# A change to a kernel

A Trainium2 kernel in raw Bass. Each change is traced through the code before it is run; then its result is given, and at the end why.

## The inputs

From the reference program:

~~~python
kernel_name = 'mk_early_fusion_d4_tok_img256_r4_1fc1f6'
~~~

The reference program's inputs, by name, type and shape:

~~~text
x: float32 [8, 3, 96, 96]
txt: float32 [8, 128, 64]
L0_tok_W: float32 [64, 768]
L0_tok_b: float32 [64]
L0_attn_in_proj_w: float32 [256, 64]
L0_attn_in_proj_b: float32 [256]
L0_attn_conv_w: float32 [128, 4]
L0_attn_conv_b: float32 [128]
L0_attn_x_proj_w: float32 [48, 128]
L0_attn_dt_proj_w: float32 [128, 16]
L0_attn_dt_proj_b: float32 [128]
L0_attn_A_log: float32 [128, 16]
L0_attn_D_ssm: float32 [128]
L0_attn_out_proj_w: float32 [64, 128]
L0_attn_out_proj_b: float32 [64]
L0_attn_ln1_g: float32 [64]
L0_attn_ln1_b: float32 [64]
L0_attn_fc1_w: float32 [256, 64]
L0_attn_fc1_b: float32 [256]
L0_attn_fc2_w: float32 [64, 256]
L0_attn_fc2_b: float32 [64]
L0_attn_ln2_g: float32 [64]
L0_attn_ln2_b: float32 [64]
L0_ffn_W1: float32 [64, 256]
L0_ffn_b1: float32 [256]
L0_ffn_Wg: float32 [256, 8]
L0_ffn_bg: float32 [8]
L0_ffn_Wd: float32 [8, 256, 64]
L0_ffn_bd: float32 [8, 64]
L1_attn_Wks: float32 [8, 64, 32]
L1_attn_Wqs: float32 [8, 64, 32]
L1_attn_Wvs: float32 [8, 64, 64]
L1_attn_Wo: float32 [8, 64, 64]
L1_ffn_hl_w: float32 [4, 16, 64]
L1_ffn_hl_b: float32 [4, 16]
L1_ffn_wq: float32 [4, 4, 16, 16]
L1_ffn_wk: float32 [4, 16, 16]
L1_ffn_wv: float32 [4, 16, 16]
L1_ffn_gate_w: float32 [4, 4, 64]
L1_ffn_gate_b: float32 [4, 4]
L1_ffn_ln_g: float32 [16]
L1_ffn_ln_b: float32 [16]
L1_ffn_fc1_w: float32 [16, 16]
L1_ffn_fc1_b: float32 [16]
L1_ffn_fc2_w: float32 [16, 16]
L1_ffn_fc2_b: float32 [16]
L1_ffn_fnorm_g: float32 [16]
L1_ffn_fnorm_b: float32 [16]
L1_ffn_fgate_w: float32 [4, 64]
L2_attn_w_qkv: float32 [1536, 64]
L2_attn_w_out: float32 [64, 512]
L2_attn_b_out: float32 [64]
L2_ffn_ln1_w: float32 [64]
L2_ffn_ln2_w: float32 [64]
L2_ffn_wq: float32 [64, 64]
L2_ffn_wk: float32 [32, 64]
L2_ffn_wv: float32 [32, 64]
L2_ffn_wo: float32 [64, 64]
L2_ffn_router_w: float32 [8, 64]
L2_ffn_w1: float32 [8, 170, 64]
L2_ffn_w2: float32 [8, 64, 170]
L2_ffn_w3: float32 [8, 170, 64]
L3_attn_Wq: float32 [64, 512]
L3_attn_bq: float32 [512]
L3_attn_Wk: float32 [64, 512]
L3_attn_bk: float32 [512]
L3_attn_Wv: float32 [64, 512]
L3_attn_bv: float32 [512]
L3_attn_Wo: float32 [512, 64]
L3_attn_bo: float32 [64]
L3_ffn_gamma: float32 [64]
L3_ffn_beta: float32 [64]
L3_ffn_Wr: float32 [64, 8]
L3_ffn_br: float32 [8]
L3_ffn_W1: float32 [8, 64, 128]
L3_ffn_b1: float32 [8, 128]
L3_ffn_W2: float32 [8, 128, 64]
L3_ffn_b2: float32 [8, 64]
~~~

## The kernel

This version passes the check below. Parts that the changes do not touch are left out, as marked.

~~~python
import math
from contextlib import ExitStack
import numpy as np
import concourse.bass as bass
from concourse import mybir
F32 = mybir.dt.float32
BF16 = mybir.dt.bfloat16
I32 = mybir.dt.int32
U32 = mybir.dt.uint32
ALU = mybir.AluOpType
ACT = mybir.ActivationFunctionType
X = mybir.AxisListType.X
# ... lines 13 to 18 left out
TP = SEQ // 2
D = 64
# ... lines 21 to 32 left out
BANK = 512
# ... lines 34 to 88 left out
def allocate(nc, ctx, w):
    def sb(name, shape, dt=F32):
        return ctx.enter_context(nc.sbuf_tensor(name, shape, dt))
    w.banks = ctx.enter_context(nc.psum_tensor("banks", [128, 8, BANK], F32))
    w.psum = [w.banks[:, i, :] for i in range(8)]
# ... lines 94 to 179 left out
def begin(nc, ctx, d, w):
# ... lines 181 to 195 left out
    with ExitStack() as inner:
# ... lines 197 to 229 left out
        def _(pe):
            pe.wait_ge(embed_in, 16)
            pe.wait_ge(patches_in, 16 * (KC // 2))
            for c in reversed(range(KC)):
                last = pe.matmul(w.psum[0][0:D, 0:B * N_IMG], embed["tokT"][:, c, :], patches[:, c, :],
# ... lines 235 to 237 left out
            for b in range(B):
                last = pe.transpose(w.psum[1][0:N_IMG, b * D:(b + 1) * D], img_featT[:, b, :], w.ident[0:D, 0:D])
            last.then_inc(img_ps, 1)
        @block.vector
        def _(dve):
# ... lines 243 to 248 left out
            dve.tensor_scalar(img_featT[:, :, :], w.psum[0][0:D, 0:B * N_IMG].rearrange("p (b t) -> p b t", b=B),
# ... lines 250 to 261 left out
            for p in range(PASSES):
                dve.tensor_copy(w.hs[p][0:N_IMG, 0:2 * NB:2, :], w.psum[1][0:N_IMG, p * NB * D:(p + 1) * NB * D].rearrange(
# ... lines 264 to 277 left out
def fold(nc, w):
    with ExitStack() as ctx:
# ... lines 280 to 289 left out
        def _(pe):
            pe.wait_ge(w.late, LATE)
            for i, (vT, wo) in enumerate(((pairs["a1_WvT"], pairs["a1_Wo"]), (pairs["a3_WvT"], pairs["a3_Wo"]))):
                rows = vT.shape[2]
                for hd in range(8):
                    at = slice(64 * (hd % 2), 64 * (hd % 2) + 64)
                    last = pe.matmul(w.psum[2 * i + hd % 2][0:rows, hd // 2 * D:(hd // 2 + 1) * D], vT[at, hd // 2, :],
# ... lines 297 to 299 left out
        def _(act):
# ... lines 301 to 303 left out
            for i, (t, rows) in enumerate(((w.a1_Wvo, D), (w.a3_Wvo, D + 1))):
                act.wait_ge(vo_done, i + 1)
                for odd in range(2):
                    act.activation(t[0:rows, odd:8:2, :], w.psum[2 * i + odd][0:rows, 0:4 * D].rearrange(
# ... lines 308 to 332 left out
            wait_back(steps, dve, back)
            steps.did(dve.scalar_tensor_tensor(out=dst, in0=wide(sums, f), scalar=1.0 / f, in1=src,
                                               op0=ALU.mult, op1=ALU.subtract, reverse1=True))
    for src, dst, squares, sums in groups:
        if centre:
            wait_back(steps, dve, back)
        x = dst if centre else src
        steps.did(dve.tensor_tensor(squares, x, x, ALU.mult))
    for src, dst, squares, sums in groups:
        wait_back(steps, dve, back)
        steps.did(dve.tensor_reduce(sums, squares, X, ALU.add))
    for i, (src, dst, squares, sums) in enumerate(groups):
        wait_back(steps, dve, back - i)
        dve.tensor_scalar(sums, sums, 1.0 / f, eps, ALU.mult, ALU.add).then_inc(var_ready, 1)
    for i, (src, dst, squares, sums) in enumerate(groups):
        dve.wait_ge(rstd_ready, base + i + 1)
        ins = dve.tensor_tensor(dst, dst if centre else src, wide(sums, f), ALU.mult)
        if ready is None:
            steps.did(ins)
        else:
            ins.then_inc(ready, 1)
def roots(pool, w, all_sums, var_ready, rstd_ready, base):
    for i, sums in enumerate(all_sums):
        pool.wait_ge(var_ready, base + i + 1)
        half = w.neg_half[0:sums.shape[0], 0:sums.shape[1]]
        pool.tensor_tensor(sums, sums, half, ALU.pow).then_inc(rstd_ready, 1)
def tiles(t, g):
    return t[:, g * U:(g + 1) * U, :]
def keep_busy(pe, w, out, n):
    for _ in range(n):
        pe.matmul(out, w.sel_bc[:, 0:1].broadcast_to([96, out.shape[0]]), w.sel_bc[:, 0:1].broadcast_to([96, out.shape[1]]),
                  start=True, stop=True)
def turn_tokens(pe, w, bank, src):
    f = src.shape[2]
    for u in range(U):
        last = pe.transpose(w.psum[bank][0:f, u * TP:(u + 1) * TP], src[:, u, :], w.ident[0:TP, 0:TP])
    return last
def mamba(nc, d, w):
    QG = NST
    Q = QG * GROUPS
    with ExitStack() as ctx:
        def sb(name, shape, dt=F32):
            return ctx.enter_context(nc.sbuf_tensor(f"mamba_{w.p}_{name}", shape, dt))
        sems = []
        def sem(name):
            sems.append(ctx.enter_context(nc.semaphore(f"mamba_{w.p}_{name}")))
            return sems[-1]
        NT = GROUPS * U
        squares = sb("squares", [TP, NT, D])
        sums = sb("sums", [TP, NT])
        xi_pad = sb("xi_pad", [DI, GROUPS, G, DCONV - 1 + SEQ])
        conv = sb("conv", [DI, GROUPS, G, SEQ])
        xi = sb("xi", [DI, GROUPS, COLS])
        gate = sb("gate", [DI, GROUPS, COLS])
        dt_low = sb("dt_low", [DTR, GROUPS, COLS])
        expo = sb("expo", [DI, GROUPS, COLS])
        rest = sb("rest", [DI, GROUPS, COLS])
        dt = sb("dt", [DI, GROUPS, COLS])
        dtx = sb("dtx", [DI, GROUPS, COLS])
        bc_parts = sb("bc_parts", [96, GROUPS, COLS], BF16)
# ... lines 393 to 414 left out
        ps = w.psum
        B_BANK, C_BANK, DECAY_BANK = 2, 4, 6
        FC1_BANKS, FC2_BANKS, TURN_BANKS = ((2, 3), (0, 7)), (5, 4), (4, 6)
        def bank(first, q):
            return ps[first + q % 2][:, 0:COLS]
        @block.gpsimd
        def _(pool):
            pool.memset(xi_pad[:, :, :, 0:DCONV - 1], 0.0).then_inc(zero_ready, 1)
            pool.wait_ge(zero_ready, 1)
            def root(i, g):
                roots(pool, w, [sums[:, g * U:(g + 1) * U]], var_ready, rstd_ready, i * GROUPS + g)
            root(0, 0)
            root(0, 1)
            for q in range(Q):
                g = q // QG
                pool.wait_ge(dtx_ready, g + 1)
                pool.wait_ge(b_ready, q + 1)
                if q >= 3:
                    pool.wait_ge(scanned, q - 2)
                pool.tensor_tensor(drive[:, q % 3, :], spread_b[:, q % 3, :], dtx[:, g, :], ALU.mult
                                   ).then_inc(drive_ready, 1)
                if q == QG + 11:
                    root(1, 0)
            root(1, 1)
            root(2, 0)
# ... lines 440 to 445 stand in the diff
            for g in range(GROUPS):
                pe.wait_ge(xT_ready, g + 1)
                for c in range(2):
                    pe.matmul(ps[2 + 2 * g + c][:, 0:COLS], w.inT[:, c * DI:(c + 1) * DI], w.xT[:, g, :],
                              start=True, stop=True).then_inc(xz_ps, 1)
            for g in range(GROUPS):
                pe.wait_ge(xi_ready, g + 1)
                pe.matmul(ps[6 + g][0:DTR, 0:COLS], w.xp_dtT[:, :], xi[:, g, :], start=True, stop=True)
                pe.matmul(ps[g][0:96, 0:COLS], w.xp_bcT[:, :, :].rearrange("p a b -> p (a b)"), xi[:, g, :],
                          start=True, stop=True).then_inc(bcd_ps, 1)
            for g in range(GROUPS):
                pe.wait_ge(low_ready, g + 1)
                pe.matmul(ps[6 + g][:, 0:COLS], w.dtT[:, :], dt_low[:, g, :], start=True, stop=True
                          ).then_inc(dt_ps, 1)
            def product_b(q):
                if q >= 2:
                    pe.wait_ge(b_ready, q - 1)
                pe.matmul(bank(B_BANK, q), w.sel_bc[:, q % QG:q % QG + 1].broadcast_to([96, 128]), bc_parts[:, q // QG, :],
                          start=True, stop=True).then_inc(b_ps, 1)
            def product_c(q):
                if q >= 2:
                    pe.wait_ge(prod_ready, q - 1)
                pe.matmul(bank(C_BANK, q), w.sel_bc[:, NST + q % QG:NST + q % QG + 1].broadcast_to([96, 128]), bc_parts[:, q // QG, :],
                          start=True, stop=True).then_inc(c_ps, 1)
# ... lines 470 to 746 left out
def combine(dve, w, steps, gates, prod, y_ps, y_read, summed, banks):
    NT = GROUPS * U
    for i in range(NT + 1):
        if i < NT:
# ... lines 751 to 753 left out
            dve.tensor_tensor(prod[:, i % 2, :, :], w.psum[banks[i % len(banks)]][0:TP, :].rearrange(
                "p (e n) -> p e n", e=8), wide(gates[:, i, :], D), ALU.mult).then_inc(y_read, 1)
        if i >= 1:
            dve.wait_ge(y_read, i)
            dve.tensor_reduce(w.xn[:, i - 1, :], prod[:, (i - 1) % 2, :, :].rearrange("p e n -> p n e"), X, ALU.add
                              ).then_inc(summed, 1)
    for g in range(GROUPS):
        dve.wait_ge(summed, (g + 1) * U)
        steps.did(dve.tensor_tensor(tiles(w.h, g), tiles(w.h, g), tiles(w.xn, g), ALU.add))
    steps.wait(dve)
def ffn0(nc, d, w):
    NT = GROUPS * U
    with ExitStack() as ctx:
        sb, sem, sems = layer_memory(nc, ctx, f"ffn0_{w.p}")
        squares, sums = sb("squares", [TP, NT, D]), sb("sums", [TP, NT])
        hid = sb("hid", [128, GROUPS, 2, COLS])
        best, code_max, total = sb("best", [TP, NT]), sb("code_max", [TP, NT]), sb("total", [TP, NT])
        z, code, hot, ex = (sb(n, [TP, NT, 8]) for n in ("z", "code", "hot", "ex"))
        prod = sb("prod", [TP, 2, 8, D])
        v_step = Steps(sem("v_step"))
        var_ready, rstd_ready, xn_ready, turned, xT_ready = sem("var", "rstd", "xn_ready", "turned", "xT_ready")
        h_ps, hid_ready, logit_ps, z_ready, ex_ready, y_ps, y_read, summed = sem(
            "h_ps", "hid_ready", "logit_ps", "z_ready", "ex_ready", "y_ps", "y_read", "summed")
        block = ctx.enter_context(nc.Block())
        ps = w.psum
        Y_BANKS = (4, 5, 6, 7)
        @block.gpsimd
        def _(pool):
# ... lines 782 to 787 stand in the diff
            for g in range(GROUPS):
                pe.wait_ge(xT_ready, g + 1)
                for c in range(2):
                    pe.matmul(ps[2 + 2 * g + c][:, 0:COLS], w.f0_W1[:, c * 128:(c + 1) * 128], w.xT[:, g, :],
                              start=True, stop=True).then_inc(h_ps, 1)
            for g in range(GROUPS):
                pe.wait_ge(hid_ready, 2 * g + 2)
                for u in range(U):
                    o = ps[g][0:TP, u * 8:(u + 1) * 8]
# ... lines 797 to 802 stand in the diff
                if i >= 4:
                    pe.wait_ge(y_read, i - 3)
                o = ps[Y_BANKS[i % 4]][0:TP, :]
                for c in range(2):
                    pe.matmul(o, hid[:, g, c, u * TP:(u + 1) * TP], w.f0_Wd[:, c, :, :].rearrange("p e n -> p (e n)"),
                              start=(c == 0), stop=False)
                pe.matmul(o, w.ones3[:, 0:TP], w.bias3[:, 0, :], start=False, stop=True
                          ).then_inc(y_ps, 1)
        @block.scalar
        def _(act):
            act.preload_act_table(ACT.Gelu)
            for g in range(GROUPS):
                act.wait_ge(turned, g + 1)
                act.activation(w.xT[0:D, g, :], ps[g][0:D, 0:COLS], ACT.Copy).then_inc(xT_ready, 1)
            for g in range(GROUPS):
                for c in range(2):
                    act.wait_ge(h_ps, 2 * g + c + 1)
                    act.activation(hid[:, g, c, :], ps[2 + 2 * g + c][:, 0:COLS], ACT.Gelu).then_inc(hid_ready, 1)
            for g in range(GROUPS):
                act.wait_ge(z_ready, g + 1)
                act.activation(tiles(ex, g), tiles(z, g), ACT.Exp).then_inc(ex_ready, 1)
        @block.vector
        def _(dve):
            normalize(dve, v_step, per_group(w.h, w.xn, squares, sums), 1e-5, var_ready, rstd_ready, 0, ready=xn_ready)
            for g in range(GROUPS):
# ... lines 828 to 849 left out
            for g in range(GROUPS):
                wait_back(v_step, dve, GROUPS - 1)
                v_step.did(dve.tensor_tensor(hots[g], hots[g], wide(total[:, g * U:(g + 1) * U], 8), ALU.mult))
            v_step.wait(dve)
            combine(dve, w, v_step, hot, prod, y_ps, y_read, summed, Y_BANKS)
        return sems
def ffn3(nc, d, w):
    NT = GROUPS * U
    with ExitStack() as ctx:
        sb, sem, sems = layer_memory(nc, ctx, f"ffn3_{w.p}")
        squares, sums = sb("squares", [TP, NT, D]), sb("sums", [TP, NT])
        hid = sb("hid", [128, 8, GROUPS, COLS])
        best, code_max, total = sb("best", [TP, NT]), sb("code_max", [TP, NT]), sb("total", [TP, NT])
        z, z2, code, hot, hot2, ex = (sb(n, [TP, NT, 8]) for n in ("z", "z2", "code", "hot", "hot2", "ex"))
        prod = sb("prod", [TP, 2, 8, D])
        v_step = Steps(sem("v_step"))
        var_ready, rstd_ready, xn_ready, turned, xT_ready = sem("var", "rstd", "xn_ready", "turned", "xT_ready")
        h_ps, hid_ready, logit_ps, z_ready, ex_ready, y_ps, y_read, summed = sem(
            "h_ps", "hid_ready", "logit_ps", "z_ready", "ex_ready", "y_ps", "y_read", "summed")
        block = ctx.enter_context(nc.Block())
        ps = w.psum
        Y_BANKS = (6, 7)
        @block.gpsimd
        def _(pool):
            for i in range(2):
# ... lines 875 to 880 stand in the diff
            for g in range(GROUPS):
                pe.wait_ge(xT_ready, g + 1)
                for u in range(U):
                    last = pe.matmul(ps[g][0:TP, u * 8:(u + 1) * 8], w.xT[:, g, u * TP:(u + 1) * TP], w.f3_Wr[:, :],
                                     start=True, stop=True)
                last.then_inc(logit_ps, 1)
            for q in range(8 * GROUPS):
                g, e = q // 8, q % 8
                if q >= 4:
                    pe.wait_ge(hid_ready, q - 3)
                pe.matmul(ps[2 + q % 4][:, 0:COLS], w.f3_W1[:, e, :], w.xT[:, g, :], start=True, stop=True
                          ).then_inc(h_ps, 1)
            for i in range(NT):
                g, u = i // U, i % U
                pe.wait_ge(hid_ready, 8 * g + 8)
                if i >= 2:
                    pe.wait_ge(y_read, i - 1)
                o = ps[Y_BANKS[i % 2]]
                pe.matmul(o[0:TP, :], w.ones3[:, 0:TP], w.bias3[:, 1, :], start=True, stop=False)
                for e in range(8):
                    last = pe.matmul(o[0:TP, e * D:(e + 1) * D], hid[:, e, g, u * TP:(u + 1) * TP], w.f3_W2[:, e, :],
                                     start=False, stop=(e == 7))
                last.then_inc(y_ps, 1)
        @block.scalar
        def _(act):
# ... lines 906 to 972 left out
        steps.did(dve.tensor_tensor(tiles(hot, g), tiles(hot, g), tiles(hot2, g), ALU.add))
def attn1(nc, d, w):
    NT, NB = GROUPS * U, G * GROUPS
    W3 = 3 * TP
    with ExitStack() as ctx:
        sb, sem, sems = layer_memory(nc, ctx, f"attn1_{w.p}")
        squares, sums = sb("squares", [TP, NT, D]), sb("sums", [TP, NT])
        below = sb("below", [128, 4, COLS])
        feat = sb("feat", [128, GROUPS, 4, COLS])
        vals = sb("vals", [TP, NT, 8, D + 1])
        probs = sb("probs", [TP, 2, 4, 2, W3])
        den = sb("den", [TP, 2, 8])
        prod = sb("prod", [TP, 2, 8, D])
        v_step = Steps(sem("v_step"))
        var_ready, rstd_ready, xn_ready, turned, xT_ready = sem("var", "rstd", "xn_ready", "turned", "xT_ready")
        kq_ps, below_ready, below_exp, feat_ready, v_ps, v_ready, ones_ready = sem(
            "kq_ps", "below_ready", "below_exp", "feat_ready", "v_ps", "v_ready", "ones_ready")
        s_ps, probs_ready, o_ps, o_read, summed = sem("s_ps", "probs_ready", "o_ps", "o_read", "summed")
        block = ctx.enter_context(nc.Block())
        ps = w.psum
        @block.gpsimd
        def _(pool):
            pool.memset(vals[:, :, :, D:D + 1], 1.0).then_inc(ones_ready, 1)
            pool.wait_ge(ones_ready, 1)
# ... lines 997 to 1002 stand in the diff
            for g in range(GROUPS):
                pe.wait_ge(xT_ready, g + 1)
                if g:
                    pe.wait_ge(feat_ready, 4 * g)
                for c in range(4):
                    wt = (w.a1_Wk, w.a1_Wq)[c // 2][:, 4 * (c % 2):4 * (c % 2) + 4, :]
                    pe.matmul(ps[2 + c][:, 0:COLS], wt.rearrange("p h k -> p (h k)"), w.xT[:, g, :],
                              start=True, stop=True).then_inc(kq_ps, 1)
                for u in range(U):
                    i = g * U + u
                    if i >= 2:
                        pe.wait_ge(v_ready, i - 1)
                    pe.matmul(ps[6 + i % 2][0:TP, :], w.xT[:, g, u * TP:(u + 1) * TP],
                              w.a1_Wvo[:, :, :].rearrange("p h n -> p (h n)"), start=True, stop=True).then_inc(v_ps, 1)
            def scores(b):
                g, at = b // G, (b % G) * SEQ
                if b:
                    pe.wait_ge(probs_ready, 4 * b)
                for c in range(2):
                    for r in range(4):
                        rows = slice(32 * r, 32 * r + 32)
                        k, q = feat[rows, g, c, at:at + SEQ], feat[rows, g, 2 + c, at:at + SEQ]
                        o = ps[r][0:TP, c * W3:(c + 1) * W3]
                        pe.matmul(o[:, 0:SEQ], k[:, 0:TP], q, start=True, stop=True)
# ... lines 1027 to 1032 left out
            keep_busy(pe, w, ps[4], 4)
            scores(0)
            keep_busy(pe, w, ps[4], 12)
            for b in range(NB):
# ... lines 1037 to 1039 left out
                for t in range(2):
                    if b:
                        pe.wait_ge(o_read, 2 * (b - 1) + t + 1)
                    for hd in range(8):
# ... lines 1044 to 1048 left out
                        if hd % 4 == 1:
                            keep_busy(pe, w, ps[4 + 2 * t + hd // 4][:, 272:BANK], 1)
# ... lines 1051 to 1072 left out
        def _(dve):
# ... lines 1074 to 1086 left out
            def finish(b):
# ... lines 1088 to 1095 left out
                for t in range(2):
# ... lines 1097 to 1101 left out
                    dve.tensor_tensor(prod[:, t, :, :].rearrange("p (c h) n -> p c h n", c=2), both[:, :, :, 0:D],
                                      scale, ALU.mult).then_inc(o_read, 1)
                for t in range(2):
                    dve.wait_ge(o_read, 2 * b + t + 1)
# ... lines 1106 to 1117 left out
def attn2(nc, d, w):
    NT, NB = GROUPS * U, G * GROUPS
    with ExitStack() as ctx:
        sb, sem, sems = layer_memory(nc, ctx, f"attn2_{w.p}")
        squares, sums = sb("squares", [TP, NT, D]), sb("sums", [TP, NT])
        kv_sq = sb("kv_sq", [TP, 2, 16, D])
        kv_var = sb("kv_var", [TP, 3, 16])
        scale = sb("scale", [TP, 3, 8])
        keys = sb("keys", [TP, NT, 512])
        vals = sb("vals", [TP, NT, 512])
        dots = sb("dots", [128, NB, 4, 128])
        dots_o = sb("dots_o", [128, NB, 4, D])
        v_step = Steps(sem("v_step"))
        var_ready, rstd_ready, xn_ready, turned, xT_ready = sem("var", "rstd", "xn_ready", "turned", "xT_ready")
        kv_ps, sq_ready, k_ready, kv_var_ready, root_ready, v_ready, kv_sum, kv_scaled = sem(
            "kv_ps", "sq_ready", "k_ready", "kv_var_ready", "root_ready", "v_ready", "kv_sum", "kv_scaled")
        zeroed, dots_ps, dots_ready, do_ps, do_ready, m_ps, m_ready, out_ps, out_read = sem(
            "zeroed", "dots_ps", "dots_ready", "do_ps", "do_ready", "m_ps", "m_ready", "out_ps", "out_read")
        block = ctx.enter_context(nc.Block())
        ps = w.psum
        BANKS = (6, 7, 4, 5)
        @block.gpsimd
        def _(pool):
            pool.memset(dots[:], 0.0).then_inc(zeroed, 1)
            pool.wait_ge(zeroed, 1)
            roots(pool, w, [s for s, in per_group(sums)], var_ready, rstd_ready, 0)
            for i in range(NT):
                pool.wait_ge(kv_scaled, i + 1)
                pool.tensor_tensor(scale[:, i % 3, :], scale[:, i % 3, :], w.neg_half[0:TP, 0:8], ALU.pow
# ... lines 1147 to 1152 stand in the diff
            for i in range(NT):
                g, u = i // U, i % U
                pe.wait_ge(xT_ready, g + 1)
                if i >= 3:
                    pe.wait_ge(k_ready, i - 2)
                    pe.wait_ge(v_ready, i - 2)
                for c, wt in enumerate((w.a2_kT, w.a2_vT)):
                    pe.matmul(ps[2 * (i % 3) + c][0:TP, :], w.xT[:, g, u * TP:(u + 1) * TP],
                              wt[:, :, :].rearrange("p h n -> p (h n)"), start=True, stop=True).then_inc(kv_ps, 1)
            for b in range(NB):
                pe.wait_ge(v_ready, 2 * b + 2)
                pe.wait_ge(k_ready, 2 * b + 2)
                for c in range(4):
                    at = slice(128 * c, 128 * c + 128)
                    for t in range(2):
                        last = pe.matmul(ps[BANKS[b]][:, at], vals[:, 2 * b + t, at], keys[:, 2 * b + t, at],
                                         start=(t == 0), stop=(t == 1))
                last.then_inc(dots_ps, 1)
            for b in range(NB):
                pe.wait_ge(dots_ready, b + 1)
                for c in range(4):
                    last = pe.matmul(ps[BANKS[b]][:, c * D:(c + 1) * D], dots[:, b, c, :], w.a2_woT[:, c, :],
                                     start=True, stop=True)
                last.then_inc(do_ps, 1)
# ... lines 1177 to 1245 left out
class Softmax:
    W3 = 3 * TP
    def __init__(self, w, halves, per, block_tiles, tile_of, at_of, slot_of, v_of, sem):
# ... lines 1249 to 1251 left out
        (self.zeroed, self.max_ps, self.max_ready, self.maxT_ps, self.shifted, self.s_ps, self.probs_ready, self.masked,
         self.o_ps, self.oT_ready, self.o_turned, self.o_read) = sem(
            "max_zeroed", "max_ps", "max_ready", "maxT_ps", "shifted", "s_ps", "probs_ready", "masked", "o_ps", "oT_ready",
            "o_turned", "o_read")
# ... lines 1256 to 1267 left out
    def pe_scores(self, pe, h, transposed):
        W3 = self.W3
        for k in range(2):
            tile, at = self.tile_of(h, k), self.at_of(h, k)
            for part in range(2):
                for r in range(4):
                    rows = slice(32 * r, 32 * r + 32)
                    q, key = self.qT[rows, tile, at:at + SEQ], self.kT[rows, tile, at:at + SEQ]
                    o = self.w.psum[self.s_bank(2 * h + r // 2) + r % 2][0:TP, k * W3:(k + 1) * W3]
# ... lines 1277 to 1286 left out
    def pe_maxima(self, pe):
        W3 = self.W3
        for h in range(self.halves):
# ... lines 1290 to 1292 left out
            for s in range(2):
                for j in range(2):
                    diagonal = self.w.psum[self.s_bank(2 * h + s) + j][0:TP, 0:2 * W3].rearrange(
# ... lines 1296 to 1302 left out
    def pe_turn_maxima(self, pe, blk):
# ... lines 1304 to 1306 left out
        for k in range(self.block_tiles):
            for i in range(4):
                last = pe.transpose(self.w.psum[6 + k][:, i * TP:(i + 1) * TP], self.maxima[:, blk % 2, k, i, :],
# ... lines 1310 to 1331 left out
    def dve_shift(self, dve, blk):
        dve.wait_ge(self.maxT_ps, blk + 1)
        for k in range(self.block_tiles):
            q = self.qT[:, blk * self.block_tiles + k, :]
            last = dve.tensor_tensor(q, q, self.w.psum[6 + k][:, 0:COLS], ALU.add)
# ... lines 1337 to 1350 left out
    def pe_values(self, pe, h):
# ... lines 1352 to 1354 left out
        if h >= 2:
            pe.wait_ge(self.o_read, h - 1)
        bank = self.w.psum[self.o_bank(h)]
# ... lines 1358 to 1368 left out
    def pe_turn_values(self, pe, h):
        pe.wait_ge(self.oT_ready, h + 1)
        for t in range(2):
            for s in range(2):
                at = 128 * (2 * t + s)
                last = pe.transpose(self.w.psum[self.o_bank(h)][0:TP, at:at + 128],
                                    self.oT[:, h % 2, s * SEQ + t * TP:s * SEQ + (t + 1) * TP], self.w.ident[:, :])
        last.then_inc(self.o_turned, 1)
    def act_weights(self, act):
        def copy_values(h):
# ... lines 1379 to 1381 left out
            act.activation(self.oT[:, h % 2, :], self.w.psum[self.o_bank(h)][:, 0:2 * SEQ], ACT.Copy
# ... lines 1383 to 1406 left out
def ffn1(nc, d, w):
    NT, NB = GROUPS * U, G * GROUPS
    R = U * 4
    with ExitStack() as ctx:
# ... lines 1411 to 1442 left out
        ps = w.psum
        def tok_ps(bank, n=D):
            return ps[bank][0:TP, 0:U * n].rearrange("p (u n) -> p u n", u=U)
        def rows4(t, g):
            return tiles(t, g).rearrange("p u (r n) -> p (u r) n", r=4)
        @block.gpsimd
        def _(pool):
            pool.memset(vals[:], 0.0).then_inc(ones_ready, 1)
            pool.wait_ge(ones_ready, 1)
            pool.memset(vals[:, :, :, 16:17], 1.0).then_inc(ones_ready, 1)
            pool.wait_ge(ones_ready, 2)
            pool.memset(sxT[D:128, :, :], 0.0).then_inc(sxT_zeroed, 1)
            pool.wait_ge(sxT_zeroed, 1)
            sm.pool_prepare(pool)
            roots(pool, w, [s for s, in per_group(sums)], var_ready, rstd_ready, 0)
            pool.wait_ge(nonzero_ready, 1)
            for h in range(2 * NB):
                for t in range(2):
                    i, n = 2 * batch_of(h) + t, 2 * pair_of(h)
                    pool.wait_ge(scaled, 2 * h + t + 1)
                    parts = ov[:, i, 64 * n:64 * n + 128].rearrange("p (n e k) -> p n e k", n=2, e=4)
                    nz = nonzero[:, i, 16 * n:16 * n + 32].rearrange("p (n k) -> p n k", n=2).unsqueeze(2).broadcast_to(
                        [TP, 2, 4, 16])
                    pool.tensor_tensor(parts, parts, nz, ALU.mult).then_inc(ov_ready, 1)
            for i in range(1, 3):
# ... lines 1468 to 1473 stand in the diff
            for g in range(GROUPS):
                pe.wait_ge(xT_ready, g + 1)
                pe.matmul(ps[2 + g][0:D, 0:COLS], w.f1_hlT[:, :], w.xT[:, g, :], start=True, stop=True)
                for u in range(U):
                    last = pe.matmul(ps[4 + g][0:TP, u * D:(u + 1) * D], w.xT[:, g, u * TP:(u + 1) * TP],
                                     w.f1_hlT[:, :], start=True, stop=True)
                last.then_inc(sx_ps, 1)
            pe.wait_ge(sxT_zeroed, 1)
            for g in range(GROUPS):
                pe.wait_ge(sxT_ready, g + 1)
                if g:
                    pe.wait_ge(v_ready, g)
                for u in range(U):
                    last = pe.matmul(ps[7][0:TP, u * D:(u + 1) * D], sxT[:, g, u * TP:(u + 1) * TP], w.f1_vT[:, :],
                                     start=True, stop=True)
                last.then_inc(v_ps, 1)
            pe.wait_ge(sxT_ready, GROUPS)
            for i in range(4 * GROUPS):
                g, n = i // 4, i % 4
                for wt, bank, copied, done in ((w.f1_qT, i % 2, q_ready, q_ps), (w.f1_kT, 2 + i % 2, k_ready, k_ps)):
                    if i >= 2:
                        pe.wait_ge(copied, i - 1)
                    pe.matmul(ps[bank][:, 0:COLS], wt[:, n, :], sxT[:, g, :], start=True, stop=True).then_inc(done, 1)
            pe.wait_ge(q_ready, 4 * GROUPS)
# ... lines 1498 to 1562 left out
        def _(dve):
# ... lines 1564 to 1576 left out
            def finish(h):
# ... lines 1578 to 1588 left out
                dve.sem_inc(sm.o_read, 1)
# ... lines 1590 to 1678 left out
def ffn2(nc, d, w):
    NT, NC = GROUPS * U, len(CHUNKS2)
    with ExitStack() as ctx:
# ... lines 1682 to 1701 left out
            "ones_ready", "qk_ps", "rope_read", "qk_ready", "v_ps", "v_ready", "att_ps")
        h_ps, silu_ready, hh_ready, logit_ps, z_ready, ex_ready, y_ps = sem(
            "h_ps", "silu_ready", "hh_ready", "logit_ps", "z_ready", "ex_ready", "y_ps")
        gate3_zeroed, gate3_ready, gate_turned, gateT_ready, gate_ps, gated = sem(
            "gate3_zeroed", "gate3_ready", "gate_turned", "gateT_ready", "gate_ps", "gated")
        yT_ready, y_turned, x2_ready = sem("yT_ready", "y_turned", "x2_ready")
        sm = Softmax(w, GROUPS, 1, 1, lambda h, k: h, lambda h, k: k * SEQ, lambda h, k: (0, 2 * k),
                     lambda h, t, j, k: vals[:, h * U + 2 * k + t, j, :], sem)
        sm.memory(sb, GROUPS)
        block = ctx.enter_context(nc.Block())
        ps = w.psum
        H_BANKS = (2, 4, 6)
        def tok_ps(bank, n=D):
            return ps[bank][0:TP, 0:U * n].rearrange("p (u n) -> p u n", u=U)
        @block.gpsimd
        def _(pool):
            pool.memset(vals[:], 0.0).then_inc(ones_ready, 1)
            pool.wait_ge(ones_ready, 1)
            pool.memset(vals[:, :, :, 16:17], 1.0).then_inc(ones_ready, 1)
            pool.wait_ge(ones_ready, 2)
            pool.memset(gate3[:], 0.0).then_inc(gate3_zeroed, 1)
            pool.wait_ge(gate3_zeroed, 1)
            sm.pool_prepare(pool)
            for i in range(3):
# ... lines 1726 to 1731 stand in the diff
                    turn_tokens(pe, w, 6 + g, tiles(src, g)).then_inc(turned, 1)
            turn(0, rn)
            for g in range(GROUPS):
                pe.wait_ge(xT_ready, g + 1)
                for j in range(2):
                    if g:
                        pe.wait_ge(rope_read, 2 * (g - 1) + j + 1)
                    for c in range(2):
                        last = pe.matmul(ps[2 * j + c][:, 0:COLS], w.f2_qkT[:, j, c, :], w.xT[:, g, :],
                                         start=True, stop=True)
                    last.then_inc(qk_ps, 1)
                for u in range(U):
                    last = pe.matmul(ps[4 + g][0:TP, u * 32:(u + 1) * 32], w.xT[:, g, u * TP:(u + 1) * TP], w.f2_vT[:, :],
                                     start=True, stop=True)
                last.then_inc(v_ps, 1)
            pe.wait_ge(rope_read, 2 * GROUPS)
            pe.wait_ge(qk_ready, 2 * GROUPS)
            pe.wait_ge(v_ready, GROUPS)
            sm.pe_maxima(pe)
            sm.pe_weights(pe)
            for g in range(GROUPS):
                pe.wait_ge(sm.o_read, g + 1)
                for u in range(U):
                    last = pe.transpose(ps[6 + g][0:D, u * TP:(u + 1) * TP], heads[:, g, u % 2, u // 2, :],
                                        w.ident[0:TP, 0:TP])
                last.then_inc(turned, 1)
            for g in range(GROUPS):
                pe.wait_ge(xT_ready, GROUPS + g + 1)
                for u in range(U):
# ... lines 1761 to 1766 stand in the diff
            for g in range(GROUPS):
                pe.wait_ge(xT_ready, 2 * GROUPS + g + 1)
                pe.wait_ge(x2_ready, g + 1)
                for u in range(U):
                    last = pe.matmul(ps[g][0:TP, u * 8:(u + 1) * 8], x2T[:, g, u * TP:(u + 1) * TP],
                                     w.f2_routerT[:, :], start=True, stop=True)
                last.then_inc(logit_ps, 1)
            for q in range(NC * GROUPS):
                g, c = q // NC, q % NC
                if q >= 3:
                    pe.wait_ge(silu_ready, q - 2)
                    pe.wait_ge(hh_ready, q - 2)
                for i in range(2):
                    half = slice(i * D, (i + 1) * D)
                    last = pe.matmul(ps[H_BANKS[q % 3] + i][0:CHUNKS2[c], 0:COLS],
                                     w.f2_w13[half, 128 * c:128 * c + CHUNKS2[c]], x2T[half, g, :],
                                     start=True, stop=True)
                last.then_inc(h_ps, 1)
            for g in range(GROUPS):
# ... lines 1786 to 1791 stand in the diff
                    pe.wait_ge(gated, q - 3)
                pe.matmul(ps[2 + q % 4][0:CHUNKS2[c], 0:COLS], w.sel_expert[:, 128 * c:128 * c + CHUNKS2[c]],
                          gateT[:, g, :], start=True, stop=True).then_inc(gate_ps, 1)
            pe.wait_ge(gateT_ready, GROUPS)
            for q in range(4):
                gate(q)
            for c, rows in enumerate(CHUNKS2):
                pe.wait_ge(gated, GROUPS * (c + 1))
                for g in range(GROUPS):
                    last = pe.matmul(ps[6][g * D:(g + 1) * D, 0:COLS], w.f2_w2T[0:rows, c, :], hh[0:rows, c, g, :],
                                     start=(c == 0), stop=(c == NC - 1))
                for q in range(GROUPS * (c + 2), min(GROUPS * (c + 3), GROUPS * NC)):
                    gate(q)
            last.then_inc(y_ps, 1)
            pe.wait_ge(yT_ready, 1)
            for u in range(U):
                last = pe.transpose(ps[7][0:TP, u * 128:(u + 1) * 128], yT[:, u * TP:(u + 1) * TP], w.ident[:, :])
            last.then_inc(y_turned, 1)
        @block.scalar
        def _(act):
            def turn(i):
                for g in range(GROUPS):
                    act.wait_ge(turned, i * GROUPS + g + 1)
                    act.activation(w.xT[0:D, g, :], ps[6 + g][0:D, 0:COLS], ACT.Copy).then_inc(xT_ready, 1)
# ... lines 1816 to 1841 left out
        def _(dve):
# ... lines 1843 to 1861 left out
            def finish(g):
# ... lines 1863 to 1871 left out
                dve.sem_inc(sm.o_read, 1)
# ... lines 1873 to 1948 left out
def attn3(nc, d, w):
    NT = GROUPS * U
    STEPS = 2 * U
    ALL = GROUPS * STEPS
# ... lines 1953 to 1957 left out
    with ExitStack() as ctx:
# ... lines 1959 to 1974 left out
        s_ps, mag_ready, third_ready, less_ready, floor_ready, kept_ready, filtered, peak_ready, shift_ready = sem(
            "s_ps", "mag_ready", "third_ready", "less_ready", "floor_ready", "kept_ready", "filtered", "peak_ready",
            "shift_ready")
        exp_ready, recip_ready, z_ready, turns_ready, rest_ready, square_ready, damp_ready = sem(
            "exp_ready", "recip_ready", "z_ready", "turns_ready", "rest_ready", "square_ready", "damp_ready")
        sin_ready, cos_ready, prod_ready, sum_ready, a_ready, aT_ps, aT_ready, used, o_read = sem(
            "sin_ready", "cos_ready", "prod_ready", "sum_ready", "a_ready", "aT_ps", "aT_ready", "used", "o_read")
        block = ctx.enter_context(nc.Block())
        ps = w.psum
        def scores_of(j):
            b = 2 * (j % 2)
            return w.banks[0:TP, b:b + 2, 0:2 * SEQ].rearrange("p a (c n) -> p a c n", c=2)
        def q_bank(i):
            return 4 if i >= 4 or i % 2 else 2
        def flat(t, j):
            return t[:, j, :, :, :].rearrange("p a c n -> p (a c n)")
        @block.gpsimd
        def _(pool):
            pool.memset(half_pi[:, :], HALF_PI).then_inc(const_ready, 1)
            pool.wait_ge(const_ready, 1)
            pool.memset(minus_half[:, :], -0.5).then_inc(const_ready, 1)
            pool.wait_ge(const_ready, 2)
            pool.memset(minus_one[:, :], -1.0).then_inc(const_ready, 1)
            pool.wait_ge(const_ready, 3)
# ... lines 1999 to 2004 stand in the diff
            def queries_keys(i):
                g, c = i // 4, i % 4
                pe.wait_ge(xT_ready, g + 1)
                if i == 2 or i == 3:
                    pe.wait_ge(q_ready, i - 1)
                    pe.wait_ge(k_ready, i - 1)
                elif i >= 4:
                    pe.wait_ge(q_ready, i)
                    pe.wait_ge(k_ready, i)
                for wt, bank, done in ((w.a3_Wq, q_bank(i), q_ps), (w.a3_Wk, q_bank(i) + 1, k_ps)):
                    pe.matmul(ps[bank][:, 0:COLS], wt[:, 2 * c:2 * c + 2, :].rearrange("p h k -> p (h k)"),
                              w.xT[:, g, :], start=True, stop=True).then_inc(done, 1)
            def values(i):
                if i >= 2:
                    pe.wait_ge(v_ready, i - 1)
                pe.matmul(ps[6 + i % 2][0:TP, :], w.xT[:, i // U, i % U * TP:(i % U + 1) * TP],
                          w.a3_Wvo[:, :, :].rearrange("p h n -> p (h n)"), start=True, stop=True).then_inc(v_ps, 1)
            def turn_weights(j):
                i = j % STEPS
                pe.wait_ge(a_ready, j + 1)
                if j:
                    pe.wait_ge(aT_ready, j)
                for par in range(2):
                    for c in range(2):
# ... lines 2029 to 2032 left out
            def weigh(j):
                tile, pair = j // 2, j % 2
                o = ps[6 + tile % 2][0:TP, 0:D]
                if pair == 0:
                    if tile >= 2:
                        pe.wait_ge(o_read, tile - 1)
# ... lines 2039 to 2050 left out
                if j >= 2:
                    pe.wait_ge(filtered, j - 1)
                at, keys = (tile % U) * TP, (tile % U) // 2 * SEQ
                for par in range(2):
                    rows = slice(64 * par, 64 * par + 64)
                    for c in range(2):
                        last = pe.matmul(ps[2 * (j % 2) + par][0:TP, c * SEQ:(c + 1) * SEQ],
                                         qf[rows, g, 2 * pair + c, at:at + TP],
                                         kf[rows, g, 2 * pair + c, keys:keys + SEQ], start=True, stop=True)
                last.then_inc(s_ps, 1)
            for i in range(4):
                queries_keys(i)
            pe.wait_ge(q_ready, 4)
            pe.wait_ge(k_ready, 4)
            for t in range(STEPS):
                scores(t)
                if t < 4:
                    for i in range(4 + t, 4 * GROUPS, 4):
                        queries_keys(i)
                else:
                    for i in range(2 * (t - 4), NT, 8):
                        values(i)
                        values(i + 1)
            pe.wait_ge(v_ready, NT)
            pe.wait_ge(q_ready, 4 * GROUPS)
            pe.wait_ge(k_ready, 4 * GROUPS)
# ... lines 2077 to 2088 stand in the diff
                act.wait_ge(turned, g + 1)
                act.activation(w.xT[0:D, g, :], ps[g][0:D, 0:COLS], ACT.Copy).then_inc(xT_ready, 1)
            def keys(i):
                act.wait_ge(k_ps, i + 1)
                act.activation(kf[:, i // 4, i % 4, :], ps[q_bank(i) + 1][:, 0:COLS], ACT.Copy).then_inc(k_ready, 1)
            def values(i):
                act.wait_ge(v_ps, i + 1)
                act.activation(vals[:, i, :], ps[6 + i % 2][0:TP, :], ACT.Copy, scale=1.0 / TURN).then_inc(v_ready, 1)
            for i in range(4):
                keys(i)
            act.wait_ge(const_ready, 3)
            def size(j):
                act.wait_ge(s_ps, j + 1)
                if j >= 2:
                    act.wait_ge(kept_ready, j - 1)
                act.activation(mag[:, j % 2, :, :, :], scores_of(j), ACT.Abs, scale=1618.0 / 8.0).then_inc(mag_ready, 1)
            def thirds(j):
                act.wait_ge(mag_ready, j + 1)
                if j >= 2:
                    act.wait_ge(filtered, j - 1)
                act.activation(flat(low, j % 2), flat(mag, j % 2), ACT.Identity, scale=1.0 / 3.0,
                               bias=minus_half[:, 0:1]).then_inc(third_ready, 1)
            def less_one(j):
                act.activation(flat(mag, j % 2), flat(mag, j % 2), ACT.Identity, bias=minus_one[:, 0:1]
                               ).then_inc(less_ready, 1)
# ... lines 2114 to 2130 left out
            def sines(j):
                i = j % STEPS
                act.wait_ge(rest_ready, j + 1)
                act.activation(flat(frac, i), flat(frac, i), ACT.Sin, scale=BELOW_2PI).then_inc(sin_ready, 1)
# ... lines 2135 to 2186 left out
        def _(dve):
# ... lines 2188 to 2193 left out
            def add_out(tile):
                dve.wait_ge(used, 2 * tile + 2)
                dve.tensor_tensor(w.h[:, tile, :], w.h[:, tile, :], ps[6 + tile % 2][0:TP, 0:D], ALU.add
                                  ).then_inc(o_read, 1)
# ... lines 2198 to 2241 left out
            def product(j):
                i = j % STEPS
                dve.wait_ge(sin_ready, j + 1)
# ... lines 2245 to 2291 left out
            dve.wait_ge(o_read, NT)
# ... lines 2293 to 2469 left out
~~~

## The check

Each version is built for the chip and then run in the instruction-level simulator with its race detector on. The run must end, and the outputs must be finite and agree with the reference within bounds. A version can fail by a data race, a semaphore race, a deadlock, NaN or inf, wrong values, a read of memory that it has not written, or a refusal by the build. The simulator fills memory that was never written with NaN and refuses most reads of bytes that still belong to an earlier tile.

## Change 1, to the kernel above

~~~diff
--- before.py
+++ after.py
@@ -440,6 +440,7 @@
             root(2, 1)
         @block.tensor
         def _(pe):
+            keep_busy(pe, w, w.psum[7], 10)
             for g in range(GROUPS):
                 pe.wait_ge(xn_ready, g + 1)
                 turn_tokens(pe, w, g, tiles(w.xn, g)).then_inc(turned, 1)
@@ -782,6 +783,7 @@
             roots(pool, w, [s for s, in per_group(sums)], var_ready, rstd_ready, 0)
         @block.tensor
         def _(pe):
+            keep_busy(pe, w, w.psum[7], 10)
             for g in range(GROUPS):
                 pe.wait_ge(xn_ready, g + 1)
                 turn_tokens(pe, w, g, tiles(w.xn, g)).then_inc(turned, 1)
@@ -797,6 +799,7 @@
                     for c in range(2):
                         pe.matmul(o, hid[:, g, c, u * TP:(u + 1) * TP], w.f0_Wg[:, c, :], start=(c == 0), stop=False)
                     last = pe.matmul(o, w.ones_row[:, 0:TP], w.f0_bg[:, :], start=False, stop=True)
+                    keep_busy(pe, w, ps[7], 1)
                 last.then_inc(logit_ps, 1)
             for i in range(NT):
                 g, u = i // U, i % U
@@ -875,6 +878,7 @@
                 roots(pool, w, [s for s, in per_group(sums)], var_ready, rstd_ready, i * GROUPS)
         @block.tensor
         def _(pe):
+            keep_busy(pe, w, w.psum[7], 20)
             for g in range(GROUPS):
                 pe.wait_ge(xn_ready, g + 1)
                 turn_tokens(pe, w, g, tiles(w.xn, g)).then_inc(turned, 1)
@@ -997,6 +1001,7 @@
             roots(pool, w, [s for s, in per_group(sums)], var_ready, rstd_ready, 0)
         @block.tensor
         def _(pe):
+            keep_busy(pe, w, w.psum[7], 10)
             for g in range(GROUPS):
                 pe.wait_ge(xn_ready, g + 1)
                 turn_tokens(pe, w, g, tiles(w.xn, g)).then_inc(turned, 1)
@@ -1147,6 +1152,7 @@
                                    ).then_inc(root_ready, 1)
         @block.tensor
         def _(pe):
+            keep_busy(pe, w, w.psum[7], 10)
             for g in range(GROUPS):
                 pe.wait_ge(xn_ready, g + 1)
                 turn_tokens(pe, w, 6 + g, tiles(w.xn, g)).then_inc(turned, 1)
@@ -1468,6 +1474,7 @@
                 roots(pool, w, [sums4[:, g * R:(g + 1) * R] for g in range(GROUPS)], var_ready, rstd_ready, i * GROUPS)
         @block.tensor
         def _(pe):
+            keep_busy(pe, w, w.psum[7], 10)
             for g in range(GROUPS):
                 pe.wait_ge(xn_ready, g + 1)
                 turn_tokens(pe, w, g, tiles(w.xn, g)).then_inc(turned, 1)
@@ -1726,6 +1733,7 @@
                 roots(pool, w, [s for s, in per_group(sums)], var_ready, rstd_ready, i * GROUPS)
         @block.tensor
         def _(pe):
+            keep_busy(pe, w, w.psum[7], 18)
             def turn(i, src):
                 for g in range(GROUPS):
                     pe.wait_ge(turn_in, i * GROUPS + g + 1)
@@ -1761,6 +1769,7 @@
                     last = pe.matmul(ps[g][0:TP, u * D:(u + 1) * D], w.xT[:, g, u * TP:(u + 1) * TP], w.f2_oT[:, :],
                                      start=True, stop=True)
                 last.then_inc(att_ps, 1)
+            keep_busy(pe, w, ps[5], 8)
             for g in range(GROUPS):
                 pe.wait_ge(turn_in, GROUPS + g + 1)
                 turn_tokens(pe, w, 6 + g, tiles(rn, g)).then_inc(turned, 1)
@@ -1786,6 +1795,7 @@
                 pe.wait_ge(gate3_ready, g + 1)
                 turn_tokens(pe, w, g, tiles(gate3, g)).then_inc(gate_turned, 1)
             pe.wait_ge(hh_ready, NC * GROUPS)
+            keep_busy(pe, w, ps[7], 8)
             def gate(q):
                 c, g = q // GROUPS, q % GROUPS
                 if q >= 4:
@@ -1999,6 +2009,7 @@
             roots(pool, w, [s for s, in per_group(sums)], var_ready, rstd_ready, 0)
         @block.tensor
         def _(pe):
+            keep_busy(pe, w, w.psum[7], 10)
             for g in range(GROUPS):
                 pe.wait_ge(xn_ready, g + 1)
                 turn_tokens(pe, w, g, tiles(w.xn, g)).then_inc(turned, 1)
@@ -2077,12 +2088,16 @@
             if STEPS < ALL:
                 scores(STEPS)
             for j in range(ALL + 1):
+                if j % STEPS == 0 and j < ALL:
+                    pe.wait_ge(sin_ready, j + 1)
+                    keep_busy(pe, w, ps[6 + j // 2 % 2][:, D:BANK], 8)
                 if j < ALL:
                     turn_weights(j)
                 if j + STEPS + 1 < ALL:
                     scores(j + STEPS + 1)
                 if j:
                     weigh(j - 1)
+                keep_busy(pe, w, ps[6 + (j + 1) // 2 % 2][:, D:BANK], 6 if j < STEPS else 2)
         @block.scalar
         def _(act):
             for g in range(GROUPS):
~~~

### Trace

1. The diff, hunk by hunk.
- mamba, ffn0, attn1, attn2, ffn1, attn3 starts: ten dummy matmuls into all of bank 7 before the first `xn_ready` wait. ffn3 has 20 and ffn2 has 18.
- ffn0 logits: one dummy into bank 7 per token tile.
- ffn2: eight into bank 5 after the `att_ps` matmuls, and eight into bank 7 after `pe.wait_ge(hh_ready, NC * GROUPS)`.
- attn3 main loop: a wait on `sin_ready` at j = 0 and j = STEPS with eight dummies, then six or two dummies each trip, in columns D:BANK of bank 6 or 7.

2. Is each new operand legal? `keep_busy` builds a [96, M] stationary and [96, N] moving operand from `w.sel_bc[:, 0:1]`. For a whole bank M = 128 and N = 512; for `[:, D:BANK]` N = 448. Each output stays in one 2 KiB bank, and both limits hold. The attn1 code already calls the helper on `ps[4]`, so the form builds.

3. Is `sel_bc` written before the earliest new read? mamba's `product_b` reads it later in the same PE stream. The loading lines are left out. The printed PE lines of mamba also read `w.inT` without a load wait, so nothing printed shows a late arrival; this remains a small open risk.

4. Do the opening dummies destroy live data in bank 7? The dummies are PE writes, and PE matmuls complete in program order. mamba next uses bank 7 in the `xp_dtT` matmul at g = 1 with `start=True`; ffn0 at i = 3 with `start=(c == 0)`; ffn3 at tile 1 with `start=True`; attn1 and attn3 in their value products with `start=True`; attn2 and ffn2 in a transpose at g = 1; ffn1 in `v_ps`. Each overwrites first, and its reader waits for that later write. A read left over from an earlier layer depends on the block exit, whose code is not printed; attn3 does end with `dve.wait_ge(o_read, NT)`.

5. ffn0 logits: does the dummy steal the increment? `last` is bound to the `ones_row` matmul before the call, and the helper returns nothing. `last.then_inc(logit_ps, 1)` therefore still marks the right matmul. The logits are in bank g and the dummy in 7, so no accumulation bits are shared.

6. ffn2, bank 5. Its earlier value output, `ps[4 + g]` at g = 1, was covered by `pe.wait_ge(v_ready, GROUPS)`. Softmax bank numbers are left out, but PE waited for `sm.o_read` of each group before turning the heads, at the end of that pipeline. The att results are in banks 0 and 1. The next use is `H_BANKS[1] + 1` = 5, with `start=True`. No printed reader is exposed.

7. ffn2, bank 7. Chunk q with q % 3 = 2 writes banks 6 and 7. The reuse rule waits for `silu_ready` and `hh_ready`, and the new dummies follow the full `hh_ready` count. Which half each reader takes is left out. If `hh` multiplies the silu result by the other half, its total covers both. Gate products use 2 to 5, so bank 7 is next written by the `yT` transpose.

8. Can the new `sin_ready` wait deadlock attn3? At j = 0 it asks for 1, at j = STEPS for STEPS + 1. Directly after, `turn_weights(j)` waits `a_ready` j + 1, and `product(j)` on the vector side waits `sin_ready` j + 1. PE already could not pass this point, nor reach `weigh(j - 1)`, before that sine if the weights come from that product. The scores for STEPS were issued earlier. The count is monotone, so the wait adds no cycle visible here.

9. Do the attn3 dummies clear the bits of an open sum? A `start=True` matmul clears has_written for the whole 2 KiB bank over its quadrants, as the Trainium skill's PSUM page says, so columns D:BANK do not protect columns 0:D. Trip j = 1 runs `weigh(0)` in bank 6, leaving tile 0 half done; the dummy goes to 6 + (2//2)%2 = 7. Trip j = 2 runs `weigh(1)` in bank 6; the dummy goes to 7. Trip j = 3 runs `weigh(2)` in bank 7; the dummy goes to 6. At odd j the open tile is (j-1)/2 and the dummy bank belongs to the next tile. For j = STEPS = 2U the leading dummy takes tile U's bank while tile U-1 is open, again the other one. No partial sum is lost.

10. Is a finished tile still being read when its bank is hit? `add_out(tile)` waits `used` at 2·tile + 2 and reads `ps[6 + tile % 2][0:TP, 0:D]` on the vector engine. Tile 0 finishes with `weigh(1)` in trip 2. Trip 3 then sends six dummies to bank 6. PE's printed wait against that read is `if tile >= 2: pe.wait_ge(o_read, tile - 1)`; in trip 3 `weigh(2)` has tile 1, so there is none. A middle case, trip 5: `weigh(4)` has tile 2 and waits `o_read` 1, covering tile 0; the dummies go to 6 + 3 % 2 = 7, where tile 1 may still be under `add_out(1)`. In general trip 2T+3 has waited for T adds and writes the bank of tile T, one short. The final trip has no `turn_weights` wait either.

11. Does disjointness of columns rescue it? The same PSUM page says a TensorE write and a VectorE read of one bank and quadrant collide even at disjoint columns. The dummy covers all 128 partitions, so it covers the quadrants of 0:TP.

12. Could another wait order it? `turn_weights(2T+3)` waits `a_ready` 2T+4 and `aT_ready` 2T+3. If the vector engine queued `add_out(T)` before producing that `a`, the read would be ordered. That order sits in the left-out lines 2198 to 2291. The add needs `weigh(2T+1)`, which PE issues only after turning step 2T+2, so queuing it after the work of step 2T+3 would be natural for avoiding a stall; it is not shown.

13. Weighing. Opening dummies and both ffn2 additions look ordered, and the accumulation bits survive. The only exposed place is attn3's per-trip dummy, whose bank may still be read by `add_out(T)`, with the printed `o_read` wait one tile short. The forecast is a PSUM bank conflict there, with real doubt because the vector queue order is unseen.

Verdict before the run: it fails with a data race (chance of passing: 46 in 100).

### Result

The version failed with a data race.

~~~text
PsumBankConflict: PSUM bank conflict (core 0): PE WRITE(banks) and the earlier DVE READ(banks) both use PSUM bank 6, partitions 0-31, and nothing orders them: the earlier instruction is DVE instruction #833 and engine PE is only synchronized with DVE instructions through #825.
Prior Instruction I-6091 : DVE TensorTensor wait:S[attn3_0_used]>=2 out=[dt.float32@h0_set:[[512, 82], [1, 64]]] in=[dt.float32@h0_set:[[512, 82], [1, 64]], dt.float32@banks_set+3072:[[4096, 82], [1, 64]]] op=AluOpType.add  update:S[attn3_0_o_read]++1
Current Instruction I-5104 :  PE Matmult out=[dt.float32@banks_set+3136:[[4096, 128], [1, 448]]] in=[dt.bfloat16@p_narrow_scan_set:[[32, 96], [0, 448]], dt.bfloat16@p_narrow_scan_set:[[32, 96], [0, 128]]] start_tensor_calc=True stop_tensor_calc=True tile_size=(128, 128) tile_position=(0, 0) 
~~~

## Trying a fix

Step 10 found it: used >= 2 marks add_out(0), DVE #833, reading bank 6 at 3072; PE's write at 3136, ordered only through #825, is trip 3's filler. The leading filler at j = STEPS is one `o_read` short by count too, though it stands behind the `sin_ready` wait. Bank 5 behind aT_ready avoids an earlier o_read wait.

~~~diff
--- before.py
+++ after.py
@@ -2091,5 +2091,5 @@
                 if j % STEPS == 0 and j < ALL:
                     pe.wait_ge(sin_ready, j + 1)
-                    keep_busy(pe, w, ps[6 + j // 2 % 2][:, D:BANK], 8)
+                    keep_busy(pe, w, ps[5][:, D:BANK], 8)
                 if j < ALL:
                     turn_weights(j)
@@ -2098,5 +2098,6 @@
                 if j:
                     weigh(j - 1)
-                keep_busy(pe, w, ps[6 + (j + 1) // 2 % 2][:, D:BANK], 6 if j < STEPS else 2)
+                pe.wait_ge(aT_ready, min(j + 1, ALL))
+                keep_busy(pe, w, ps[5][:, D:BANK], 6 if j < STEPS else 2)
         @block.scalar
         def _(act):
~~~

Banks 6 and 7 no longer take fillers inside the loop. Before it, q_ready and k_ready free bank 5; afterwards aT_ready covers any read of turned weights there. The next turn_weights makes the same wait before any new PE work, and min caps the last count at ALL, so a new deadlock is unlikely. The risks are an unseen other use of bank 5, likely none, and a second fault hidden in another layer. Chance of passing: 85 in 100.

The patched version passed the check.

The patched version passed, unrun on a chip; the conflict is cured, since the fillers inside the loop leave banks 6 and 7. The run does not prove the `j = STEPS` hunk alone. The forecast's "before any new PE work" is false: at `j = STEPS` eight fillers precede `turn_weights`. That `turn_weights` may use bank 5, and nothing else does, rested on left-out lines. Given up: fillers in the wait for `aT_ready`.

## Why change 1 failed

The deciding rule is the Trainium skill's PSUM page: accesses of two engines to one bank and quadrant must be ordered, disjoint columns or not. Before the change, in the printed lines, PE wrote banks 6 and 7 in this loop only through `weigh`, whose `o_read` wait covers the bank's last reader. A chip is exposed too: overlapping accesses raise error 1004, and the read mostly gets wrong data. That overlap was not run on a chip.

The trace in hindsight. The forecast was right. Step 10 decided it, and step 11 supplied the bank rule.

Step 13's "The only exposed place is attn3's per-trip dummy" stands. The eight leading dummies at j = STEPS take tile U's bank, last used by tile U-2, while `weigh` has waited only for `o_read` U-2, which covers tiles 0 to U-3; but the `sin_ready` wait before them reaches, through `sines` and its `rest_ready` wait, a vector instruction issued after `add_out(U-2)`, so they are ordered. The patched version sends them to bank 5.

The result settles step 12's doubt: the vector queue has the add after everything PE had waited for. Step 3 (load of `sel_bc`), steps 6 and 7 (Softmax banks, half readers) and step 8 (how `a` is produced) rested on left-out lines.

To carry over. When filler matmuls are added to a PSUM bank that another engine drains in the same quadrants, count, for the first trips, a general trip and each special trip, whether the semaphore value PE has already waited for covers that bank's last reader; unused columns give no protection.
